# A change to a kernel

A Trainium2 kernel in raw Bass. Each change is traced through the code before it is run; then its result is given, and at the end why.

## The inputs

From the reference program:

~~~python
kernel_name = 'mk_xattn_ffn_d4_seqx_r8_367e93'
~~~

The reference program's inputs, by name, type and shape:

~~~text
x: float32 [4, 512, 128]
ctx_1024: float32 [4, 77, 128]
mask_BxS2_bf1: bool [4, 77]
mask_Bx1xSxS2_fk1: float32 [4, 1, 512, 77]
mask_BxS2_bk0: bool [4, 77]
L0_xattn_Wq: float32 [128, 128]
L0_xattn_bq: float32 [128]
L0_xattn_Wk: float32 [128, 128]
L0_xattn_bk: float32 [128]
L0_xattn_Wv: float32 [128, 128]
L0_xattn_bv: float32 [128]
L0_xattn_Wo: float32 [128, 128]
L0_xattn_bo: float32 [128]
L0_ffn_Wg: float32 [128, 8]
L0_ffn_gamma: float32 [8, 128]
L0_ffn_beta: float32 [8, 128]
L0_ffn_W1: float32 [8, 128, 512]
L0_ffn_b1: float32 [8, 512]
L0_ffn_W2: float32 [8, 512, 128]
L0_ffn_b2: float32 [8, 128]
L1_xattn_ln_x_g: float32 [128]
L1_xattn_ln_x_b: float32 [128]
L1_xattn_ln_l_g: float32 [128]
L1_xattn_ln_l_b: float32 [128]
L1_xattn_qn_g: float32 [64]
L1_xattn_kn_g: float32 [64]
L1_xattn_Wq: float32 [128, 1024]
L1_xattn_Wkv: float32 [128, 2048]
L1_xattn_Wout: float32 [1024, 128]
L1_xattn_bout: float32 [128]
L1_ffn_router_w: float32 [8, 128]
L1_ffn_actor_w1: float32 [50, 128]
L1_ffn_actor_b1: float32 [50]
L1_ffn_actor_w2: float32 [6, 50]
L1_ffn_actor_b2: float32 [6]
L1_ffn_gate_w: float32 [8, 336, 128]
L1_ffn_up_w: float32 [8, 336, 128]
L1_ffn_down_w: float32 [8, 128, 336]
L2_xattn_wq: float32 [128, 128]
L2_xattn_bq: float32 [128]
L2_xattn_wk: float32 [128, 128]
L2_xattn_bk: float32 [128]
L2_xattn_wv: float32 [128, 128]
L2_xattn_bv: float32 [128]
L2_xattn_wo: float32 [128, 128]
L2_xattn_bo: float32 [128]
L2_ffn_P_w: float32 [64, 128]
L2_ffn_U1: float32 [12, 64]
L2_ffn_U2: float32 [12, 64]
L2_ffn_U3: float32 [12, 64]
L2_ffn_W1: float32 [12, 512, 128]
L2_ffn_W2: float32 [12, 128, 512]
L2_ffn_b2: float32 [12, 128]
L3_xattn_ln_gamma: float32 [128]
L3_xattn_ln_beta: float32 [128]
L3_xattn_Wq: float32 [128, 512]
L3_xattn_Wkv: float32 [128, 1024]
L3_xattn_Wout: float32 [512, 128]
L3_ffn_router_w: float32 [128, 8]
L3_ffn_router_b: float32 [8]
L3_ffn_sw1: float32 [128, 256]
L3_ffn_sb1: float32 [256]
L3_ffn_sw2: float32 [256, 128]
L3_ffn_sb2: float32 [128]
L3_ffn_rw1: float32 [8, 128, 256]
L3_ffn_rb1: float32 [8, 256]
L3_ffn_rw2: float32 [8, 256, 128]
L3_ffn_rb2: float32 [8, 128]
~~~

## The kernel

This version passes the check below. Parts that the changes do not touch are left out, as marked.

~~~python
import math
from collections import namedtuple
from contextlib import ExitStack
import concourse.bass as bass
from concourse import mybir
F32 = mybir.dt.float32
F32R = mybir.dt.float32r
U8 = mybir.dt.uint8
U32 = mybir.dt.uint32
ALU = mybir.AluOpType
ACT = mybir.ActivationFunctionType
AX = mybir.AxisListType
P = 128
BATCH, SEQ, KEYS = 4, 512, 77
TILES = BATCH * SEQ // P
# ... lines 16 to 24 left out
class Core:
    def __init__(self, nc, ctx, dram, layers):
        self.nc, self.ctx, self.dram, self.layers = nc, ctx, dram, layers
        self.ps = ctx.enter_context(nc.psum_tensor("banks", [P, 8, 512], F32))
# ... lines 29 to 45 left out
    def sb(self, ctx, name, shape, dt=F32):
        return ctx.enter_context(self.nc.sbuf_tensor(f"sb_{name}", shape, dt))
# ... lines 48 to 80 left out
def constants(c, norm, fetch):
# ... lines 82 to 84 left out
    early = c.ctx.enter_context(ExitStack())
    made = LatentContext(c, early)
# ... lines 87 to 136 left out
    return made, early
# ... lines 138 to 157 left out
class Norm:
    def __init__(self, c, tag, turn, early=3, inner_eps=None, gain=None, shift=None, split=False):
        self.early = early
        self.c, self.split, self.inner_eps, self.gain, self.shift = c, split, inner_eps, gain, shift
# ... lines 162 to 227 left out
    def wait(self, eng, b=BATCH - 1):
# ... lines 229 to 234 left out
def cross_attention(c, norm, fetch, nxt, tag, H, D, score_scale, mask):
    nc, ps = c.nc, c.ps
    FB = H * D // P
# ... lines 238 to 242 left out
    biased = split = FB == 1
    on_pe = split and mask == "scaled"
    def masked_on_pe(n):
        return on_pe and n < TILES and n % 2 == 1
    with ExitStack() as ctx:
# ... lines 248 to 250 left out
        kdiag = c.sb(ctx, f"{tag}_kdiag", [P, BATCH, FB, HB, KEYS], F32R if split else F32)
        if split:
# ... lines 253 to 281 left out
        PV, Y, Q = (6, 7, (6, 6)) if split else (5, 6, (7, 4))
        if split:
# ... lines 284 to 291 left out
        AHEAD, SCORES_AT = 3, GROUPS - 2 if split else GROUPS
        def later(n, k):
            return 0 <= n + k < TILES
        with nc.Block() as block:
# ... lines 296 to 301 left out
            def _(pool):
# ... lines 303 to 330 left out
                if split:
                    low_keys(0)
                if split:
# ... lines 334 to 336 left out
                if split:
# ... lines 338 to 340 left out
                for n in range(TILES):
                    if split and n % TPB == 2 and n // TPB + 1 < BATCH:
# ... lines 343 to 346 left out
                    if split and n in (3, 6):
                        low_keys(n // 3 + 1)
                    if biased and n == 4:
                        norm.wait(pool)
                        add_bias(HALVES)
            @block.tensor
            def _(pe):
                fetch.wait(pe, "w")
                for j in range(FB):
                    pe.matmul(ps[:, K_AT[j], 0:BATCH * KEYS], wk[:, j * P:(j + 1) * P], c.ctxT[:].rearrange("p b k -> p (b k)"),
                              start=True, stop=True).then_inc(k_done, 1)
                for b in range(BATCH):
                    if FB > 1:
                        pe.wait_ge(kT_ready, b + 1)
                    at = ps[0:KEYS, V_AT, b * P:(b + 1) * P] if FB == 1 else ps[0:KEYS, V_AT[b], :]
                    pe.matmul(at, c.ctxT[:, b, :], wv[:], start=True, stop=True).then_inc(v_done, 1)
                def queries(b, j):
                    if j >= 2:
                        pe.wait_ge(q_ready, b * FB + j - 1)
                    pe.matmul(ps[:, Q[j % 2], :], wq[:, j * P:(j + 1) * P], c.normT[:, b * SEQ:(b + 1) * SEQ], start=True, stop=True).then_inc(q_done, 1)
                def wait_scores_read(n):
                    if mask is None or masked_on_pe(n):
                        pe.wait_ge(shifted, n + 1)
                    else:
                        pe.wait_ge(masked, masks_added(n) + 1)
                def scores(n):
                    b, i = n // TPB, n % TPB
                    if i == 0 and split:
                        pe.wait_ge(kdiag_low_ready, b + 1)
                        pe.wait_ge(q_low_ready, b + 1)
                    elif i == 0:
                        pe.wait_ge(q_ready, b * FB + FB)
                    if i == 0:
                        pe.wait_ge(kdiag_ready, (b + 1) * FB)
                    if n > 0:
                        wait_scores_read(n - 1)
                    t = i * P
                    keys = kdiag[:, b:b + 1]
                    if split:
                        high, low = (x[:, b:b + 1].rearrange("p b j (g h) k -> p (b j g) (h k)", g=BANKS) for x in (kdiag, kdiag_low))
                        for g in range(BANKS):
                            last = split_product(pe, ps[:, g, 0:H // BANKS * KEYS], (q_high[:, b % HALVES, t:t + P], q_low[:, b % HALVES, t:t + P]),
                                                 (high[:, g], low[:, g]), stop=not masked_on_pe(n))
                        if masked_on_pe(n):
                            if n == 1:
                                pe.wait_ge(eye_ready, 1)
                            pe.wait_ge(mask_parted, n // 2 + 1)
                            for x in (mask_high, mask_low):
                                for g in range(BANKS):
                                    last = pe.matmul(ps[:, g, 0:H // BANKS * KEYS], eye[:], x[:, n // 2, :], start=False, stop=x is mask_low)
                    else:
                        for j in range(FB):
                            last = pe.matmul(ps[:, j // 2, j % 2 * HB * KEYS:(j % 2 + 1) * HB * KEYS], qT[:, b % HALVES, j, t:t + P],
                                             keys[:, :, j].rearrange("p b h k -> p (b h k)"), start=True, stop=True)
                    last.then_inc(scored, 1)
                def turn(n, g):
                    pe.wait_ge(normed, n * 2 + g * 2 // GROUPS + 1)
                    if g >= 2:
                        pe.wait_ge(turn_read, n * GROUPS + g - 1)
                    for a in range(GROUP):
                        h = g * GROUP + a
                        last = pe.transpose(ps[0:KEYS, TURN + g % 2, a * P:(a + 1) * P], prob[:, n % PROBS, h * KEYS:(h + 1) * KEYS], c.ident[:])
                    last.then_inc(turned, 1)
                def product(n, g):
                    if n == 0 and g == 0 and biased:
                        pe.wait_ge(v_ready, GROUP)
                    pe.wait_ge(turn_read, n * GROUPS + g + 1)
                    for a in range(GROUP):
                        h = g * GROUP + a
                        if FB == 1:
                            last = pe.matmul(ps[a * COLS:(a + 1) * COLS, PV, 0:P], v_all[:, n // TPB, h, :], probT[:, h, :], start=(g == 0), stop=(g == GROUPS - 1))
                        else:
                            last = pe.matmul(ps[h % 2 * D:(h % 2 + 1) * D, PV, h // 2 * P:(h // 2 + 1) * P], v_all[:, n // TPB, h, :], probT[:, h, :], start=True, stop=True)
                    if g == GROUPS - 1:
                        last.then_inc(pv_done, 1)
                def output(n):
                    pe.wait_ge(mixed_ready, n + 1)
                    pe.wait_ge(y_added, n + 1)
                    for j in range(FB):
                        last = pe.matmul(ps[:, Y, 0:P], mixedT[:, j * P:(j + 1) * P], wo[:, j, :], start=(j == 0), stop=(j == FB - 1))
                    last.then_inc(y_done, 1)
                def tile(n):
                    project = list(range(FB)) if n % TPB == 0 and later(n, TPB) else []
# ... lines 430 to 440 stand in the diff
                        if g == SCORES_AT and later(n, AHEAD):
                            scores(n + AHEAD)
                        product(n, g)
# ... lines 444 to 450 stand in the diff
                for j in range(FB):
                    queries(0, j)
                if split:
                    keep_busy(pe, c, TURN, 10)
                for n in range(AHEAD):
                    scores(n)
                    if n == 0 and split:
                        keep_busy(pe, c, TURN, 10)
                    if n == 1:
                        norm.turn(pe, 2, TURN)
                        norm.turn(pe, 3, TURN + 1)
                        if split:
                            keep_busy(pe, c, PV, 12)
                norm.wait(pe)
                for n in range(TILES):
# ... lines 466 to 471 stand in the diff
                if biased:
                    act.wait_ge(k_done, 1)
                    act.activation(kT[:, 0, :], ps[:, K_AT[0], 0:BATCH * KEYS], ACT.Identity, bias=c.vec(f"{tag}_bk")).then_inc(kT_ready, 1)
                    act.wait_ge(kT_ready, 1)
                    act.activation(kT_high[:], kT[:], ACT.Copy).then_inc(k_high_ready, 1)
                    if on_pe:
                        fetch.wait(act, "mask")
                        act.activation(mask_raw[:], masks, ACT.Copy, scale=-1e9).then_inc(mask_scaled, 1)
                else:
                    for j in range(FB):
                        act.wait_ge(k_done, j + 1)
                        act.activation(kT[:, j, :], ps[:, K_AT[j], 0:BATCH * KEYS], ACT.Copy).then_inc(kT_ready, 1)
                    for b in range(BATCH):
                        act.wait_ge(v_done, b + 1)
                        act.activation(v_all[:, b].rearrange("k h v -> k (h v)"), ps[0:KEYS, V_AT[b], :], ACT.Copy).then_inc(v_ready, 1)
                norm.roots(act, norm.early, BATCH)
                def queries(b, j):
                    act.wait_ge(q_done, b * FB + j + 1)
                    if biased:
                        act.activation(qT[:, b % HALVES, j, :], ps[:, Q[j % 2], :], ACT.Identity, bias=bq[:], scale=score_scale).then_inc(q_ready, 1)
                    else:
                        act.activation(qT[:, b % HALVES, j, :], ps[:, Q[j % 2], :], ACT.Copy, scale=score_scale).then_inc(q_ready, 1)
                def high_queries(b):
                    act.wait_ge(q_ready, b + 1)
                    act.activation(q_high[:, b % HALVES], qT[:, b % HALVES, 0, :], ACT.Copy).then_inc(q_high_ready, 1)
                def exps(n):
                    act.wait_ge(shifted, n + 1)
                    act.activation(prob[:, n % PROBS, :], prob[:, n % PROBS, :], ACT.Exp).then_inc(exped, 1)
                def group_turned(n, g):
                    act.wait_ge(turned, n * GROUPS + g + 1)
                    act.activation(probT[:, g * GROUP:(g + 1) * GROUP, :].rearrange("k h t -> k (h t)"), ps[0:KEYS, TURN + g % 2, :], ACT.Copy).then_inc(turn_read, 1)
                def mixed(n):
                    act.wait_ge(pv_done, n + 1)
                    act.activation(mixedT[:], ps[:, PV, 0:FB * P], ACT.Copy).then_inc(mixed_ready, 1)
                def tile(n):
                    project = list(range(FB)) if n % TPB == 0 and later(n, TPB) else []
                    for g in range(GROUPS):
                        if project:
                            queries(n // TPB + 1, project.pop(0))
                        if g == SCORES_AT and later(n, 2):
                            exps(n + 2)
                        group_turned(n, g)
                    for j in project:
                        queries(n // TPB + 1, j)
                    mixed(n)
                    if SCORES_AT == GROUPS and later(n, 2):
                        exps(n + 2)
                    if split and n % TPB == 0 and later(n, TPB):
                        high_queries(n // TPB + 1)
                if biased:
                    act.wait_ge(prepared, 1)
                for j in range(FB):
                    queries(0, j)
                if split:
                    high_queries(0)
                if on_pe:
                    act.wait_ge(mask_scaled, 1)
                    act.activation(mask_high[:].rearrange("p n (h k) -> p n h k", k=KEYS), bcast(mask_raw[:, 1:TILES:2], [None, TPB, None]),
                                   ACT.Copy).then_inc(mask_high_ready, 1)
                exps(0)
                norm.take(act, 2, TURN)
                norm.take(act, 3, TURN + 1)
                exps(1)
                for n in range(TILES):
                    tile(n)
                    if n == TILES - 2:
                        nxt.norm.roots(act, 0, 3)
                nxt.norm.take(act, 0, 0)
                nxt.norm.take(act, 1, 1)
            @block.vector
            def _(dve):
                if biased:
                    dve.tensor_scalar(bq[:], c.vec(f"{tag}_bq"), score_scale, None, ALU.mult).then_inc(prepared, 1)
                def spread_keys(b):
                    member = c.head16[:].rearrange("p (a g) -> p g a", g=GROUP) if FB == 1 else c.pairsum[:, 0:P:D].unsqueeze(1)
                    for j in range(FB):
                        dve.wait_ge(k_high_ready if split else kT_ready, j + 1)
                        dve.tensor_tensor(kdiag[:, b, j].rearrange("p (g a) k -> p g a k", g=member.shape[1]),
                                          bcast((kT_high if split else kT)[:, j, b * KEYS:(b + 1) * KEYS], list(member.shape[1:]) + [None]),
                                          bcast(member, [None, None, KEYS]), ALU.mult).then_inc(kdiag_ready, 1)
                norm.moments(dve, norm.early, BATCH)
                if split:
# ... lines 554 to 556 left out
                norm.scales(dve, norm.early, BATCH)
# ... lines 558 to 814 left out
def dense_experts(c, norm, fetch, nxt, tag, router_kind, kind, R, F, lag):
# ... lines 816 to 824 left out
    with ExitStack() as ctx:
# ... lines 826 to 850 left out
        with nc.Block() as block:
# ... lines 852 to 1010 left out
            def _(act):
# ... lines 1012 to 1040 left out
                norm.roots(act, norm.early, BATCH)
# ... lines 1042 to 1059 left out
            def _(dve):
# ... lines 1061 to 1124 left out
                norm.moments(dve, norm.early, BATCH)
                if folded:
                    shifted(0)
                norm.scales(dve, norm.early, BATCH)
# ... lines 1129 to 1231 left out
def latent_attention(c, norm, fetch, nxt, made):
# ... lines 1233 to 1248 left out
    with ExitStack() as ctx:
# ... lines 1250 to 1294 left out
        with nc.Block() as block:
# ... lines 1296 to 1352 left out
            def _(pe):
                def project(out, p, kind, tokens):
# ... lines 1355 to 1363 left out
                def use_side(kind, of):
# ... lines 1365 to 1369 left out
                    if kind == KL:
# ... lines 1371 to 1374 left out
                        last = project(out, p, 1, norm.parts(b * SEQ, (b + 1) * SEQ))
                    elif kind == Q:
                        last = project(out, p, 0, norm.parts(b * SEQ, (b + 1) * SEQ))
# ... lines 1378 to 1400 left out
                    elif kind == KC:
                        pe.wait_ge(w_parted, of + 1)
                        last = project(out[:, 0:BATCH * KEYS], of, 1, (made.cT_high[:], made.cT_low[:]))
# ... lines 1404 to 1557 left out
            def _(act):
                norm.roots(act, norm.early, BATCH)
# ... lines 1560 to 1661 left out
            def _(dve):
# ... lines 1663 to 1712 left out
                norm.moments(dve, norm.early, BATCH)
# ... lines 1714 to 1718 left out
                norm.scales(dve, norm.early, BATCH)
# ... lines 1720 to 1782 left out
def mixture_addressed(c, norm, fetch, nxt):
    nc, ps, tag = c.nc, c.ps, "L2f"
    L, HID, ADDR, K = 12, 512, 64, 3
    FB = HID // P
# ... lines 1787 to 1789 left out
    with ExitStack() as ctx:
# ... lines 1791 to 1819 left out
        with nc.Block() as block:
# ... lines 1821 to 1938 left out
            def _(act):
                norm.roots(act, norm.early, BATCH)
# ... lines 1941 to 1967 left out
            def _(dve):
                step = InOrder(dve, order)
                norm.moments(dve, norm.early, BATCH)
                norm.part(dve, 0)
                norm.scales(dve, norm.early, BATCH)
# ... lines 1973 to 2070 left out
def program(nc, dram, out, layers=(0, 8)):
    with ExitStack() as ctx:
# ... lines 2073 to 2094 left out
        norms = [
            Norm(c, "L0", 0),
            Norm(c, "L0f", 1, inner_eps=1e-6, split=True),
            Norm(c, "L1", 2, early=2, inner_eps=1e-5, gain=c.vec("L1_lg"), shift=c.vec("L1_lb"), split=True),
            Norm(c, "L1f", 3, early=2, split=True),
            Norm(c, "L2", 4, early=2),
            Norm(c, "L2f", 5, split=True),
            Norm(c, "L3", 6, inner_eps=1e-5, gain=c.vec("L3_g"), shift=c.vec("L3_b")),
            Norm(c, "L3f", 7, split=True),
        ]
        made, early = constants(c, norms[layers[0]], fetches[layers[0]])
# ... lines 2106 to 2115 left out
        for i in range(layers[0], layers[1]):
            if i > 2:
                early.close()
# ... lines 2119 to 2145 left out
    both = lambda n: np.concatenate([a[f"L3_ffn_s{n}"][None], a[f"L3_ffn_r{n}"]])
# ... lines 2147 to 2184 left out
~~~

## The check

Each version is built for the chip and then run in the instruction-level simulator with its race detector on. The run must end, and the outputs must be finite and agree with the reference within bounds. A version can fail by a data race, a semaphore race, a deadlock, NaN or inf, wrong values, a read of memory that it has not written, or a refusal by the build. The simulator fills memory that was never written with NaN and refuses most reads of bytes that still belong to an earlier tile.

## Change 1, to the kernel above

~~~diff
--- before.py
+++ after.py
@@ -430,11 +430,16 @@
                     def next_queries():
                         if project:
                             queries(n // TPB + 1, project.pop(0))
+                    early = split and project and n > 0
+                    if early:
+                        output(n - 1)
                     next_queries()
                     turn(n, 0)
                     next_queries()
                     turn(n, 1)
                     next_queries()
+                    if n > 0 and not early:
+                        output(n - 1)
                     for g in range(GROUPS):
                         if g > 0 and g + 1 < GROUPS:
                             turn(n, g + 1)
@@ -444,7 +449,6 @@
                         next_queries()
                     if SCORES_AT == GROUPS and later(n, AHEAD):
                         scores(n + AHEAD)
-                    output(n)
                 if not biased:
                     pe.wait_ge(v_ready, BATCH)
                 norm.wait(pe, 0)
@@ -466,6 +470,7 @@
                     tile(n)
                 wait_scores_read(TILES - 1)
                 nxt.norm.turn(pe, 0, 0)
+                output(TILES - 1)
                 nxt.norm.turn(pe, 1, 1)
             @block.scalar
             def _(act):
~~~

### Trace

1. The hunks, in order.
- Hunk 1a: in `tile(n)`, `early = split and project and n > 0`, then `output(n - 1)` ahead of the first `next_queries()`. Touches mixedT, banks Y and PV/Q, and `mixed_ready`, `y_added`, `y_done`.
- Hunk 1b: otherwise `output(n - 1)` runs after `turn(n, 1)` and the third `next_queries()`, when n > 0.
- Hunk 2: the trailing `output(n)` of `tile` goes, with its two waits.
- Hunk 3: `output(TILES - 1)` lands between `nxt.norm.turn(pe, 0, 0)` and `nxt.norm.turn(pe, 1, 1)`.

2. Is every output issued once, in order? TILES = 4*512/128 = 16. Tile 0 issues none; tiles 1 to 15 issue 0 to 14; the tail issues 15. `early` is evaluated before any pop: with `project` non-empty it becomes `n > 0`; with an empty list it is `[]`, falsy. Tiles 4 and 8 take the early path when split. Tile 12 has `later(12, 4)` false, so an empty project and the late path. `y_done` still reaches 16.

3. Does a query overwrite PV before ACT reads it? Split has `PV, Y, Q = (6, 7, (6, 6))`. At tile 4, `queries(1, 0)` writes all 512 columns of bank 6, while `mixed(3)` reads that bank. The removed `output(3)` carried the wait, and the early call restores it: `pe.wait_ge(mixed_ready, 4)` precedes the query. At tile 0 no product has run. Other tiles issue no query. Without split, Q is banks 7 and 4 against PV 5 and Y 6, so queries moved ahead of the output share no bank with it. Closed by the `early` branch.

4. Does `product(n, 0)` overwrite PV unread? It restarts bank PV with `start`. Both placements of `output(n - 1)` stand before the g loop and wait `mixed_ready >= n`, incremented by the activation that reads PV. At tile 1 the value is 1, at tile 15 it is 15. That holds.

5. mixedT is one buffer: can `mixed(n)` overwrite it while `output(n - 1)` still reads? `mixed(n)` waits `pv_done >= n + 1`, incremented by the last product of tile n, which follows `output(n - 1)` on PE. The Trainium skill's TensorE page states that matmuls start and complete in program order, so the increment implies the output is finished. For the tail, `output(15)` has no later writer in this layer's printed code.

6. Do the turns lose a guard by running ahead of the output? `turn(n, 0)` and `turn(n, 1)` have no `turn_read` wait for g < 2. Their old contents were read by ACT in tile n-1. `product(n-1, GROUPS-1)` waited `turn_read >= n*GROUPS`, covering every earlier group, and still precedes these turns on PE. The output's wait was not needed here.

7. Bank Y: `output(n-1)` waits `y_added >= n`, unchanged with the call. So the reader of the previous Y is still awaited; its code is left out.

8. Can ACT and PE block each other? Non-split tile 4 is the sharpest place: `queries(1, 2)`, where FB reaches 3, now before `output(3)`, waits `q_ready`. ACT reaches its tile 4 queries after `mixed(3)` (needs `pv_done` 4, already issued) and `exps(5)` (needs `shifted` 6; scores(5) were issued in tile 2). None needs `output(3)` from PE directly. Early tile 4: `output(3)` needs `mixed(3)`, which is ahead of ACT's tile 4 queries. No PE/ACT cycle.

9. Can the producer of `normed` or `shifted` be behind `y_done`? `turn(n, 0)` and `turn(n, 1)` now wait `normed` (2n+1, or 2n+2 for the second turn with two groups) before `output(n-1)`. If one in-order engine waits `y_done` n before producing that, the result is a cycle. That loop is left out. Printed slack: scores run three tiles ahead and `exps(n)` falls in ACT tile n-2, so the probabilities exist well before; the printed lines show no such cycle.

10. The tail: `nxt.norm.turn(pe, 0, 0)` now precedes `output(15)`. `nxt.norm.roots(act, 0, 3)` runs after ACT tile 14, so the first three batches are meant to be ready before tile 15's sum; batch 0 covers tiles 0 to 3. Whether the scales precede the last `y_done` wait is in lines left out. Bank 0 is released by `wait_scores_read(TILES - 1)`, still ahead; bank 0 and Y differ. ACT's `take(0, 0)` stands after `mixed(15)`, so it does not hold `mixed_ready` back.

11. Operands are unchanged, no buffer is added, and names resolve: `output` and `split` are defined in scope. The riskiest access is the query into bank 6 at tiles 4 and 8, closed by the early `output(n - 1)` with its `mixed_ready` wait. The remaining risk is a hang through the unprinted vector order of steps 9 and 10; no printed line forms it. The forecast is a pass.

Verdict before the run: it passes the check (chance of passing: 77 in 100).

### Result

The version passed the check. It also gave the right result on a Trainium2 chip.

## Why change 1 passed

A near version failed with a data race:

~~~text
PsumBankConflict: PSUM bank conflict (core 0): Activation READ(banks) and the earlier PE WRITE(banks) both use PSUM bank 6, partitions 0-31, and nothing orders them: the earlier instruction is PE instruction #275 and engine Activation is only synchronized with PE instructions through #274.
Prior Instruction I-632 :  PE Matmult out=[dt.float32@banks_set+3072:[[4096, 128], [1, 512]]] in=[dt.float32@sb_normT_set+1024:[[2048, 128], [1, 512]], dt.float32@sb_fetched0_set+256:[[2300, 128], [1, 128]]] start_tensor_calc=True stop_tensor_calc=True tile_size=(128, 128) tile_position=(0, 0)  update:S[L0_q_done]++1
[cut]
~~~

From that version to this one:

~~~diff
--- before.py
+++ after.py
@@ -431,4 +431,7 @@
                         if project:
                             queries(n // TPB + 1, project.pop(0))
+                    early = split and project and n > 0
+                    if early:
+                        output(n - 1)
                     next_queries()
                     turn(n, 0)
@@ -436,5 +439,5 @@
                     turn(n, 1)
                     next_queries()
-                    if n > 0:
+                    if n > 0 and not early:
                         output(n - 1)
                     for g in range(GROUPS):
~~~

Where it could most easily have broken is bank 6. With `split`, `PV, Y, Q = (6, 7, (6, 6))` gives the attention product and the query projection one bank. `mixed(n)` reads it, and `queries` has no wait of its own for j < 2. Before the change, `output(n)` closed each tile with `pe.wait_ge(mixed_ready, n + 1)`, which guarded the next tile's query.

The near version always issued `output(n - 1)` after `turn(n, 1)`, so the first `next_queries()` ran unguarded. Its message names PE instruction #275, a matmul into `banks_set+3072`, which is bank 6 (3072 / 512). The moving operand `sb_normT_set+1024` is batch 2, so this is `queries(2, 0)` of tile 4. The Activation READ is likely `mixed(3)`, with PE #274 likely the last product of tile 3; the message does not print that instruction in full.

Here `early` puts `output(n - 1)`, with its `mixed_ready` wait, ahead of the query at tiles 4 and 8. The rule that decides comes from the PSUM page and the message: two engines on one bank and quadrant must be ordered. The `mixed_ready` wait in the code supplies the order.

The trace in hindsight. Step 3 decided it: it found the shared bank and the `early` branch that restores the wait.
Step 3 is false in "At tile 4, `queries(1, 0)`": n // TPB + 1 is 4 // 4 + 1 = 2, so it is `queries(2, 0)`, as the message's offset 1024 shows. It is also false in "Other tiles issue no query": tile 8 issues `queries(3, 0)`, which the same `early` branch guards.
Step 8 is false in the same way, "`queries(1, 2)`": at tile 4 it is `queries(2, 2)`.
Steps 7, 9 and 10 rested on left-out lines. The pass settles that no deadlock arises in the simulated run from turning ahead of the output, or from `nxt.norm.turn(pe, 0, 0)` ahead of `output(TILES - 1)`; the chip run also gave the right result.

To carry over. When a call that carries a wait is moved later on a queue, check each instruction it now follows for a PSUM bank which that wait had protected, especially where two uses share one bank under only one setting such as `split`.
